# A change to a kernel

A Trainium2 kernel in raw Bass. Each change is traced through the code before it is run; then its result is given, and at the end why.

## The inputs

From the reference program:

~~~python
kernel_name = 'mk_flamingo_gated_d2_seqx_r8_112fb4'
~~~

The reference program's inputs, by name, type and shape:

~~~text
x: float32 [64, 64, 128]
ctx_1024: float32 [64, 64, 128]
g_xattn: float32 [2]
g_ffn: float32 [2]
L0_xattn_wq: float32 [128, 128]
L0_xattn_wk: float32 [128, 128]
L0_xattn_wv: float32 [128, 128]
L0_xattn_wo_w: float32 [128, 128]
L0_xattn_wo_b: float32 [128]
L0_ffn_gate_w: float32 [64, 128]
L0_ffn_gate_bias: float32 [64]
L0_ffn_Wg: float32 [64, 88, 128]
L0_ffn_Wu: float32 [64, 88, 128]
L0_ffn_Wd: float32 [64, 128, 88]
L0_ffn_Sg: float32 [176, 128]
L0_ffn_Su: float32 [176, 128]
L0_ffn_Sd: float32 [128, 176]
L1_xattn_W_q: float32 [128, 128]
L1_xattn_b_q: float32 [128]
L1_xattn_W_k: float32 [128, 128]
L1_xattn_b_k: float32 [128]
L1_xattn_W_v: float32 [128, 128]
L1_xattn_b_v: float32 [128]
L1_xattn_W_o: float32 [128, 128]
L1_xattn_b_o: float32 [128]
L1_ffn_Wg: float32 [128, 8]
L1_ffn_W1: float32 [8, 128, 512]
L1_ffn_b1: float32 [8, 512]
L1_ffn_W2: float32 [8, 512, 128]
L1_ffn_b2: float32 [8, 128]
~~~

## The kernel

This version passes the check below. Parts that the changes do not touch are left out, as marked.

~~~python
import numpy as np
from contextlib import ExitStack
import concourse.bass as bass
from concourse import mybir
ALU = mybir.AluOpType
ACT = mybir.ActivationFunctionType
AX = mybir.AxisListType
F32 = mybir.dt.float32
F32R = mybir.dt.float32r
BF16 = mybir.dt.bfloat16
I32 = mybir.dt.int32
U32 = mybir.dt.uint32
P = 128
BATCH, SEQ, D = 64, 64, 128
TOK = BATCH * SEQ
HEADS, HD = 16, 8
EPS = 1e-5
MASKED = -1e30
GB = 4
GTOK = GB * SEQ
GROUPS = TOK // GTOK
LAGS = 6
STEPS = GROUPS + LAGS - 1
FULL = GROUPS + 2
STRIPS = 4
VW = HD + 1
E0, I0, TOPG0 = 64, 88, 4
RSCALE = 2.5
WROW = 2 * I0 + P
TILES = TOK // P
TOPK0 = 8
HALVES = 2
HGROUPS = GROUPS // HALVES
# ... lines 34 to 41 stand in the diff
SHB = TILES // 2
HRTB = BLOCKS // NB
RTB = HALVES * HRTB
NBT = SHB + RTB
XR = 3
YR = 2
SHIFT_AT = HRTB + 4
PIECES = 4
SOONER = 11
EARLY_GROUPS = SOONER // 2
LATE_RING = 7
COMBINE_AT = [HRTB + 7 + t * 11 // 3 for t in range(SOONER)]
FILL_GATHERS = (7, 7, 8)
TABLES_AT = (6, 18)
LATER = 5
FIRST_SHIFT = 12
EARLY = 5
E1, F1 = 8, 512
SHARED = 176
ROUTED0 = E0 * I0
CHUNKS = ((ROUTED0 + SHARED) // P + 1, E1 * F1 // P)
CW = (3 * P, 2 * P)
PERIOD = 11 * P
TOPK1 = 2
FC = F1 // P
ROW1 = P + E1
W1C, W2C, W2B, W1E, W1ROW = F1 + FC, F1 + FC, 2 * F1 + FC, 2 * F1 + FC + P, 2 * F1 + FC + ROW1
BLOCKS1 = TOK // HALVES * TOPK1 // P + E1
HROWS1 = E1 * CAP + E1 * P
ROWS1 = HALVES * HROWS1
BATCHES1 = BLOCKS1 // NB
RT1 = HALVES * BATCHES1
NBLOCKS1 = HALVES * BLOCKS1
WRING = 4
FTILES = 4
LATE_Y = (1, 6)
PARTS = ((0, 2), (2, 8), (8, 16), (16, 24), (24, 32))
C_ID, C_JM, C_HM, C_COS, C_SIN, C_BAND, C_TRI, C_END = 0, 128, 130, 134, 198, 262, 326, 390
B_LE, B_LT, B_BASE, B_ROW, B_AT, B_OFF, B_SHIFT, B_END = 0, 128, 192, 320, 512, 896, 1024, 1152
K_BASE, K_AT, K_OFF, K_NUM, K_BACK, K_NONE, K_ONE, K_END = 0, 16, 96, 112, 114, 146, 154, 218
K_FILE = K_END + E1 * ROW1
def constants():
# ... lines 84 to 88 left out
    half = D // 2
# ... lines 90 to 100 left out
def spread_rows():
# ... lines 102 to 106 left out
    for h in range(HALVES):
        b[0, B_BASE + h * E0:B_BASE + (h + 1) * E0] = e * (CAP - P)
        b[1, B_BASE + h * E0:B_BASE + (h + 1) * E0] = e * P
        b[2, B_BASE + h * E0:B_BASE + (h + 1) * E0] = h * E0 * (CAP - P)
        b[3, B_BASE + h * E0:B_BASE + (h + 1) * E0] = h * (HROWS - E0 * (CAP - P))
        b[:, B_AT + h * BLOCKS:B_AT + (h + 1) * BLOCKS] = np.arange(BLOCKS) + h * HROWS // P
        b[:, B_OFF + h * E0:B_OFF + (h + 1) * E0] = (e * CAP + h * HROWS) * D
        b[:, B_SHIFT + h * E0:B_SHIFT + (h + 1) * E0] = h * BLOCKS * P - (e * CAP + h * HROWS)
    b[:, B_ROW:B_AT] = np.arange(BLOCKS)
    k = np.zeros((P, K_FILE), np.float32)
    e = np.arange(E1)
    for h in range(HALVES):
        mine = slice(h * E1, (h + 1) * E1)
        k[0, K_BASE:K_AT][mine] = e * (CAP - P)
        k[1, K_BASE:K_AT][mine] = e * P
        k[2, K_BASE:K_AT][mine] = h * E1 * (CAP - P)
        k[3, K_BASE:K_AT][mine] = h * (HROWS1 - E1 * (CAP - P))
        k[4, K_BASE:K_AT][mine] = -1
        k[:, K_AT + h * BLOCKS1:K_AT + (h + 1) * BLOCKS1] = np.arange(BLOCKS1) + h * HROWS1 // P
        k[:, K_OFF:K_NUM][:, mine] = (e * CAP + h * HROWS1) * ROW1
# ... lines 127 to 131 left out
    pads[:, :, D:] = (TOK * TOPK1 + (E1 + e) * P + row[:, None])[:, :, None]
    return b, k
def build(nc, A, out):
    x_dram = A["x"].rearrange("b s d -> (b s) d").rearrange("(t p) d -> p t d", p=P)
    out_dram = out.rearrange("b s d -> (b s) d").rearrange("(t p) d -> p t d", p=P)
    with ExitStack() as ctx:
# ... lines 138 to 141 left out
        bank = [ctx.enter_context(nc.psum_tensor(f"bank{i}", [P, 512], F32)) for i in range(8)]
        score = bank[0:4]
        w0, w1, w2, w3 = bank[4:8]
        xs = nc.dram_tensor("expert_rows", (ROWS, D), I32).ap()
        flat = xs.rearrange("r d -> (r d)")
        ys = nc.dram_tensor("expert_results", (HALVES * BLOCKS * P, D), I32).ap()
        xs1 = nc.dram_tensor("expert_rows1", (ROWS1, ROW1), I32).ap()
        flat1 = xs1.rearrange("r d -> (r d)")
        ys1 = nc.dram_tensor("expert_results1", (TOK * TOPK1 + 2 * E1 * P, D), I32).ap()
        x = sb("x", [P, TOK])
        xn2T = sb("xn2T", [P, TILES, ROW1])
        xn2all = xn2T[:, :, 0:D]
# ... lines 154 to 157 left out
        blk = sb("blk", [P, B_END])
        lei = sb("lei", [P, P], BF16)
        ones = sb("ones", [P, P], BF16)
        base = sb("base", [P, HALVES, E0], BF16)
        total = sb("total", [P, HALVES, E0], BF16)
        one = sb("one", [P, 2])
        zero = sb("zero", [P, ROW1])
# ... lines 165 to 180 left out
        yg1 = late_rows[:].rearrange("p u t k d -> p (u t k d)").rearrange("p (t k d) -> p t k d", k=TOPK1, d=D)
# ... lines 182 to 188 left out
        nblk = sb("nblk", [P, 4, HALVES])
        wtot = sb("wtot", [P, TILES])
        gates = sb("gates", [P, 4])
        tabT = sb("tails", [1, HALVES * E0], I32)
        nblkP = sb("nblkP", [E0, HALVES, P])
        shift_row = sb("shift_row", [P, HALVES, E0])
        blk1 = sb("blk1", [P, K_END])
        base1 = sb("base1", [P, HALVES, E1], BF16)
        total1 = sb("total1", [P, HALVES, E1], BF16)
# ... lines 198 to 203 left out
        nblk1 = sb("nblk1", [P, 4, HALVES])
        ends1 = sb("ends1", [E1, HALVES, BLOCKS1])
        tabs1 = sb("tabs1", [1, 2 * E1 + 2 * NBLOCKS1], I32)
        tabT1 = tabs1[:, 0:HALVES * E1]
# ... lines 208 to 246 left out
        tabs = sb("tabs", [P, 1024], I32)
        junk = sb("junk", [P, 2, TOPK0, E0])
        tabW, tabR = tabs[0:1, 0:HALVES * BLOCKS], tabs[0:1, 512:512 + HALVES * BLOCKS]
# ... lines 250 to 271 left out
        s_wexp, s_pad = sem("experts_loaded"), sem("pads_zeroed")
        s_tail, s_scat = [[sem(f"{n}{h}") for h in range(HALVES)] for n in ("tails_zeroed", "rows_scattered")]
# ... lines 274 to 288 left out
        s_cnt, s_nb, s_tab = sem("blocks_summed"), sem("blocks_known"), sem("tables")
# ... lines 290 to 299 left out
        def layer_semaphores(L):
            names = (
# ... lines 302 to 304 left out
                "at", "at_copied", "y", "resid", "stats2", "varp2", "rstd2", "neg2", "xn2", "x2t", "x2t_copied",
# ... lines 306 to 318 left out
        def table_part(n):
            return [(h, n - TABLES_AT[h]) for h in range(HALVES) if 0 <= n - TABLES_AT[h] < 4]
        def has_group(j):
            return [0 <= j - lag < GROUPS for lag in range(LAGS)]
        def registers(eng, table, at, n, top):
            _, values = nc.values_load_multi_w_load_instructions(
                table[:, at:at + n], engines=(eng.engine,), min_val=0, max_val=top,
                skip_runtime_bounds_check_because="the table holds clamped block numbers")
            return values
# ... lines 328 to 330 left out
        STORED = [[((h * HRTB - u + YR - 1) // YR) * 16 for u in range(YR)] for h in range(1, HALVES + 1)]
        GATHERED = [(HTILES // 4 + rounds(u)) * TOPK0 * 16 for u in range(YR)]
        SCATTERED = [[GATHERED[u] + ((h * BATCHES1 - u + YR - 1) // YR) * NB * 16 for u in range(YR)] for h in range(1, HALVES + 1)]
# ... lines 334 to 336 left out
        def _(sp):
# ... lines 338 to 355 left out
                    sp.dma_start(bcol[:, 2:3], A["L1_bv"].rearrange("(n a) -> n a", a=1)).then_inc(S["others"], 16)
                    sp.dma_start(bcol[:, 0:1], A["L1_bq"].rearrange("(n a) -> n a", a=1)).then_inc(S["others"], 16)
                    sp.dma_start(bcol[:, 1:2], A["L1_bk"].rearrange("(n a) -> n a", a=1)).then_inc(S["others"], 16)
            def load_x(part):
                t, end = PARTS[part]
                sp.dma_start(x[:, t * P:end * P].rearrange("p (t d) -> p t d", d=P), x_dram[:, t:end, :]).then_inc(s_x[part], 16)
            mixed = A["mix0"].rearrange("p (c w) -> p c w", w=CW[0])
            def load_piece(e, c, times, q, r, n):
                experts, chunks = slice(e, e + 16 * (times - 1) + 1, 16), slice(c, c + 11 * (times - 1) + 1, 11)
                for half in range(2):
                    sp.dma_start(wexp[:, experts, half * I0 + q:half * I0 + q + n], mixed[:, chunks, half * P + r:half * P + r + n]).then_inc(s_wexp, 16)
                sp.dma_start(wexp[q:q + n, experts, 2 * I0:WROW], mixed[r:r + n, chunks, 2 * P:3 * P]).then_inc(s_wexp, 16)
            def load_experts():
                starts = sorted(set(range(0, PERIOD, I0)) | set(range(0, PERIOD, P)))
                for n, (i, k) in enumerate(zip(starts, starts[1:] + [PERIOD])):
                    sp.wait_ge(layers[0]["vp"], n // 3 + 1)
                    load_piece(i // I0, i // P, 5 if k <= SHARED else 4, i % I0, i % P, k - i)
            def load_mixture():
                mixed1 = A["mix1"].rearrange("p (e c a n) -> p e c a n", e=E1, c=FC, a=2)
                for e in range(E1):
                    sp.wait_ge(layers[1]["vp"], e + 1)
                    for a, at in ((0, 0), (1, W2C)):
                        sp.dma_start(wx[:, e, at:at + F1].rearrange("p (c n) -> p c n", c=FC), mixed1[:, e, :, a, :]).then_inc(s_ffw, 16)
                sp.dma_start(wx[:, :, W1E:W1ROW], A["sel1"][:, K_ONE:K_END].rearrange("p (e n) -> p e n", e=E1)).then_inc(s_ffw, 16)
                sp.dma_start(wx[:, :, F1:F1 + FC], A["b1"].rearrange("p (e c) -> p e c", e=E1)).then_inc(s_ffw, 16)
                for e in range(E1):
                    sp.dma_start(wx[:, e, W2B:W1E], A["L1_ffn_b2"][e:e + 1, :].to_broadcast([P, P])).then_inc(s_ffw, 16)
            def zero_late_tails(h):
                sp.wait_ge(l_tab, (1, 4)[h])
                for e in range(0, E1, 4):
                    for at in registers(sp, tabT1, h * E1 + e, 4, (ROWS1 - E1 * P - P) * ROW1):
                        sp.dma_start(flat1[bass.ds(at, P * ROW1)].rearrange("(p d) -> p d", d=ROW1), zero[:].bitcast(I32)).then_inc(s_tail[h], 16)
            def load_late_rows(m):
                if m == 0:
                    sp.wait_ge(s_comb, TILES * TOPK0)
                if m >= XR:
                    sp.wait_ge(l_xt, m - XR + 1)
                    sp.wait_ge(s_norm, 4 * HALVES + 3 * (m - XR + 1))
                rows[m] = registers(sp, tabR1, m * NB, NB, (ROWS1 - P) * ROW1)
# ... lines 395 to 401 stand in the diff
                if m >= XR:
                    sp.wait_ge(b_xt, SHB + m - XR + 1)
                rows[m] = registers(sp, tabR, m * NB, NB, (ROWS - P) * D)
                for b in range(NB):
                    sp.dma_start(xg[:, m % XR, b, :].bitcast(I32), flat[bass.ds(rows[m][b], P * D)].rearrange("(p d) -> p d", d=D)).then_inc(s_load[m % XR], 16)
            def load_results(h):
                for u in range(YR):
                    sp.wait_ge(s_gath[u], SCATTERED[h][u])
                for q in range(HTILES // FTILES):
                    t = h * HTILES + q * FTILES
                    if h:
                        sp.wait_ge(l_comb, (q + 1) * FTILES * TOPK1)
                    sp.dma_start(yg1[:, q * FTILES:(q + 1) * FTILES, :, :].bitcast(I32),
                                 ys1[t * P * TOPK1:(t + FTILES) * P * TOPK1, :].rearrange("(t p k) d -> p t k d", p=P, k=TOPK1)).then_inc(results_back(q)[0], 16)
            def store_out(h):
                for t in range(h * HTILES, (h + 1) * HTILES, FTILES):
                    sp.wait_ge(l_comb, (t + FTILES) * TOPK1)
                    sp.dma_start(out_dram[:, t:t + FTILES, :],
                                 x[:, t * P:(t + FTILES) * P].rearrange("p (t d) -> p t d", d=P)).then_inc(s_out, 16)
            load_x(0)
            sp.dma_start(cst[:], A["cst"]).then_inc(s_const, 16)
            first_weights(0, layers[0])
            sp.dma_start(blk[:], A["sel0"]).then_inc(s_spread, 16)
            sp.dma_start(blk1[:], A["sel1"][:, 0:K_END]).then_inc(s_spread, 16)
            load_x(1)
            small(0, layers[0])
            for part in range(2, len(PARTS)):
                load_x(part)
# ... lines 430 to 445 stand in the diff
            sp.wait_ge(layers[0]["qp"], GROUPS)
            sp.wait_ge(s_tab, 3)
            for m in range(RTB):
                if m == HRTB:
                    sp.wait_ge(s_tail[1], E0 * 16)
                    sp.wait_ge(s_scat[1], HTILES * TOPK0 * 16)
                    sp.wait_ge(s_tab, 6)
                load_rows(m)
                if m == 4:
                    sp.wait_ge(s_tab, 4)
                if 4 <= m < 4 + E0 // 8:
                    for e in (0, 4):
                        zero_tails(E0 + (m - 4) * 8 + e, 4)
                if m == HRTB // 2:
                    sp.wait_ge(s_slot, GROUPS * 2)
                    first_weights(1, layers[1])
                    small(1, layers[1])
            load_mixture()
            for h in range(HALVES):
                zero_late_tails(h)
                sp.wait_ge(l_tab, (3, 6)[h])
                sp.wait_ge(s_tail[h], (E0 + E1) * 16)
                sp.wait_ge(s_scat[h], HTILES * (TOPK0 + TOPK1) * 16)
                for m in range(h * BATCHES1, (h + 1) * BATCHES1):
                    load_late_rows(m)
                    if m == BATCHES1 + 5:
                        load_results(0)
            store_out(0)
            load_results(1)
            store_out(1)
            sp.wait_ge(s_out, TILES // FTILES * 16)
        N_FIRST, N_OTHERS = 3 * 16, 6 * 16
        N_MIX = (2 * E1 + 2 + E1) * 16
        N_EXP = 26 * 3 * 16
        @block.tensor
        def _(pe):
            ident = cst[:, C_ID:C_ID + P]
            def attention(L):
                S = layers[L]
                pe.wait_ge(s_setup, 5)
                pe.wait_ge(S["weights"], (L + 1) * N_FIRST)
                if L:
                    pe.wait_ge(S["others"], N_OTHERS)
                    pe.matmul(w2[:, 384:512], bcol[:, 2:3].to_broadcast([P, P]), wo[:], start=True, stop=True).then_inc(s_once, 1)
# ... lines 490 to 492 left out
                def step(j, f, m, v, b, r, k, piece=""):
# ... lines 494 to 528 left out
                    def values(u):
# ... lines 530 to 534 left out
                        for pair in range(4):
                            h = u * 4 + pair % 2 * 2
                            at = pair // 2 * 8 * VW + (u % 2 * 4 + pair % 2 * 2) * VW
                            for b2 in range(2):
                                mm = pe.matmul(w2[b2 * SEQ:(b2 + 1) * SEQ, at:at + 2 * VW],
# ... lines 540 to 572 left out
                    def back_attn():
# ... lines 574 to 581 left out
                        mm.then_inc(S["at"], 1)
# ... lines 583 to 623 left out
                        if piece == "out": back_out()
                        if piece == "turn": back_turn()
                        if piece == "logits": back_logits()
                        if piece == "rank": rank_rows()
                        return
                    if v: turn(0)
                    if r: back_turn()
                    if m: scores()
                    if r: back_logits()
                    if f: project_v()
                    if v: values(0); turn(1)
                    if b: back_attn()
                    if m: shift(0)
                    if f: turn_x()
                    if b: back_out()
                    if v: values(1); turn(2)
                    if m: shift(1)
                    if f: project_k()
                    if v: values(2); turn(3)
                    if m: shift(2)
                    if f: project_q()
                    if k: rank_rows()
                    if v: values(3)
                    if m: shift(3)
                slots(step, FULL)
                return step
            def late_tables(h, part, w):
                if part == 0:
                    pe.wait_ge(l_cum, (h + 1) * HGROUPS)
                    return pe.matmul(w[0:E1, 0:1], total1[:, h, :], ones[:, 0:1], start=True, stop=True, skip_group_check=True)
                if part == 1:
                    pe.wait_ge(l_nb, h * 5 + 4)
                    return pe.matmul(w[0:E1, 1:2], blk[0:E1, B_LE:B_LE + E1], nblk1[0:E1, 2, h:h + 1], start=True, stop=True, skip_group_check=True)
                pe.wait_ge(l_nb, h * 5 + 5)
                pe.matmul(w[0:1, 192:192 + BLOCKS1], one[0:E1, 0:1], ends1[:, h, :], start=True, stop=True, skip_group_check=True)
                return pe.matmul(w[0:1, 256:256 + BLOCKS1], nblk1[0:E1, 3, h:h + 1], ends1[:, h, :], start=True, stop=True, skip_group_check=True)
            def block_tables(h, part):
                mine = slice(h * BLOCKS, (h + 1) * BLOCKS)
                if part == 0:
# ... lines 663 to 673 stand in the diff
                    mm = pe.matmul(w2[0:1, mine], nblk[0:E0, 3, h:h + 1], work2[0:E0, 0, mine], start=True, stop=True, skip_group_check=True)
                mm.then_inc(s_cnt, 1)
            def experts(step):
                S = layers[0]
                pe.wait_ge(s_wexp, N_EXP)
                pe.wait_ge(S["probs"], GROUPS * 4)
                pe.wait_ge(S["pt_copied"], GROUPS * 4)
                pe.wait_ge(S["o_done"], GROUPS * 2)
                ident = cst[:, C_ID:C_ID + P]
                offsets = {}
                def turn_rows(n):
                    m = n - SHB
                    if m >= 0:
                        pe.wait_ge(s_load[m % XR], (m // XR + 1) * NB * 16)
                    if n > 1:
                        pe.wait_ge(b_xtc, n - 1)
                    for b in range(NB if m >= 0 else 2):
                        mm = pe.transpose(bank[n % 2][:, b * P:(b + 1) * P], xg[:, m % XR, b, :] if m >= 0 else xn2all[:, 2 * n + b, :], ident)
                    mm.then_inc(b_xt, 1)
                def gate_up(n):
                    m = n - SHB
                    pe.wait_ge(b_xtc, n + 1)
                    if m in (0, HRTB):
                        pe.wait_ge(s_tab, (2, 5)[m // HRTB])
                    if m >= 0:
                        offsets[m] = registers(pe, tabW, m * NB, NB, (E0 - 1) * WROW)
                    if n == SHB + 1:
                        pe.wait_ge(s_key, GROUPS)
                        pe.wait_ge(b_yc, SHB - 1)
                    for h in range(2):
                        if 0 < n <= SHB:
                            pe.wait_ge(b_h, 2 * (n - 1) + h + 1)
                        elif n > SHB + 1:
                            pe.wait_ge(b_h, 2 * (n - 2) + h + 1)
                        out = bank[(2 + 2 * (n % 2) if m >= 0 else 2) + h]
                        if m < 0:
                            mm = pe.matmul(out[:, 0:4 * I0], xgT[:, n % 2, h, :], wexp[:, E0:E0 + 2, 0:2 * I0], start=True, stop=True)
                        else:
                            for b in range(2):
                                mm = pe.matmul(out[:, b * 2 * I0:(b + 1) * 2 * I0], xgT[:, n % 2, 2 * h + b, :],
                                               wflat[:, bass.ds(offsets[m][2 * h + b], 2 * I0)], start=True, stop=True, skip_group_check=True)
                        mm.then_inc(b_gu, 1)
                def turn_hidden(n):
                    pe.wait_ge(b_h, 2 * n + 2)
                    for h, part in table_part(n - 1):
                        pe.wait_ge((s_nb, s_nb, s_tab, s_tab)[part], h * 6 + (1, 6)[part] if part < 2 else (part, 3 + part)[h])
                    if n:
                        pe.wait_ge(b_htc, n)
                    for b in range(NB):
                        mm = pe.transpose(bank[6][0:I0, b * P:(b + 1) * P], hm[:, n % 2, b, :], ident)
                    mm.then_inc(b_ht, 1)
                def down(n):
                    m = n - SHB
                    pe.wait_ge(b_htc, n + 1)
                    if n:
                        pe.wait_ge(b_yc, n)
                    if n == SHB - 1:
                        pe.wait_ge(S["lg_read"], GROUPS)
                    for b in range(NB):
                        if m < 0:
                            mm = pe.matmul(bank[4 if n < SHB - 1 else 7][:, b // 2 * P:(b // 2 + 1) * P], hT[0:I0, n % 2, b, :],
                                           wexp[0:I0, E0 + b % 2, 2 * I0:WROW], start=b % 2 == 0, stop=b % 2 == 1, skip_group_check=True)
                        else:
                            mm = pe.matmul(bank[7][:, b * P:(b + 1) * P], hT[0:I0, n % 2, b, :],
                                           wflat[0:I0, bass.ds(offsets[m][b] + 2 * I0, P)], start=True, stop=True, skip_group_check=True)
                    mm.then_inc(b_y, 1)
                turn_rows(0)
                gate_up(0)
                turn_rows(1)
                for n in range(NBT + 1):
                    if n + 1 < NBT: gate_up(n + 1)
                    if n + 2 < NBT: turn_rows(n + 2)
                    if n < NBT: turn_hidden(n)
                    if n: down(n - 1)
                    for h, part in table_part(n):
                        pe.wait_ge(b_htc, n + 1)
                        block_tables(h, part)
                    if n == 0: step(FULL, *has_group(FULL), "attn"); step(FULL, *has_group(FULL), "turn")
                    if n == 1: step(FULL, *has_group(FULL), "out"); step(FULL, *has_group(FULL), "logits")
                    if n == 3: step(FULL, *has_group(FULL), "rank")
                    if n == 5: step(FULL + 1, *has_group(FULL + 1), "turn"); step(FULL + 1, *has_group(FULL + 1), "rank")
                    if n == 6: step(FULL + 1, *has_group(FULL + 1), "logits")
                    if n == 10: step(FULL + 2, *has_group(FULL + 2), "rank")
            def late_experts(step):
                S = layers[1]
                pe.wait_ge(s_ffw, N_MIX)
                pe.wait_ge(l_tab, 3)
                pe.wait_ge(S["probs"], GROUPS * 4)
# ... lines 762 to 765 left out
                def turn_rows(m):
# ... lines 767 to 769 left out
                    for b in range(NB):
                        mm = pe.transpose(bank[0][:, b * P:(b + 1) * P], xg1[:, m % XR, b, 0:D], ident)
                    mm.then_inc(l_xt, 1)
                def up(i):
                    m = i // NB
                    if i % NB == 0:
                        pe.wait_ge(l_xtc, m + 1)
                        offsets[m] = registers(pe, tabW1, m * NB, NB, (E1 - 1) * W1ROW)
# ... lines 778 to 817 left out
        def _(act):
            def attention(L):
# ... lines 820 to 830 left out
                def step(j, f, m, v, b, r, k, piece=""):
# ... lines 832 to 855 left out
                    def copy_attn():
                        act.wait_ge(S["at"], B + 1)
# ... lines 858 to 934 left out
            def experts(step):
# ... lines 936 to 952 left out
                def store_rows(m):
                    act.wait_ge(b_yc, SHB + m + 1)
                    act.dma_start(ys[m * NB * P:(m + 1) * NB * P, :].rearrange("(b p) d -> p b d", p=P), yb[:, m % YR, :, :].bitcast(I32)).then_inc(s_store[m % YR], 16)
# ... lines 956 to 998 left out
        def _(dve):
# ... lines 1000 to 1007 left out
            dve.memset(zero[:, 0:D], 0.0)
            def constants_spread():
                dve.wait_ge(s_spread, 32)
                dve.tensor_copy(lei[:], blk[:, B_LE:B_LE + P]).then_inc(s_setup, 1)
                dve.tensor_copy(zero[:, D:ROW1], blk1[:, K_NONE:K_ONE]).then_inc(s_setup, 1)
                dve.tensor_copy(base1[:].rearrange("p h e -> p (h e)"), blk1[:, K_BASE:K_AT])
                dve.tensor_copy(base[:].rearrange("p h e -> p (h e)"), blk[:, B_BASE:B_ROW]).then_inc(s_setup, 1)
            dve.tensor_copy(vm[:].rearrange("p a b h x -> p (a b h) x")[:, :, HD].rearrange("p (n t) -> p n t", t=2),
                            cst[:, C_JM:C_JM + 2].unsqueeze(1).to_broadcast([P, 3 * GB * HEADS // 2, 2]))
            def attention(L):
                S = layers[L]
                E = (E0, E1)[L]
                def split_row():
                    at = L * 9
                    for i in range(3):
                        dve.wait_ge(s_row, at + 2 * i + 1)
                        a = dve.tensor_copy(row_part[:, i, :], row_f[:])
                        a.then_inc(s_row, 1)
                        if i < 2:
                            dve.wait_ge(s_row, at + 2 * i + 2)
                            a = dve.tensor_tensor(row_f[:], row_f[:], row_part[:, i, :], ALU.subtract)
                            a.then_inc(s_row, 1)
                    dve.wait_ge(s_row, at + 6)
                    dve.tensor_scalar(row_sum[:], row_part[:, 0, :], cst[:, C_ID:C_ID + 1], None, ALU.mult).then_inc(s_row, 1)
                    for i in (1, 2):
                        dve.wait_ge(s_row, at + 6 + i)
                        dve.scalar_tensor_tensor(row_sum[:], row_part[:, i, :], cst[:, C_ID + i:C_ID + i + 1], row_sum[:], ALU.mult, ALU.add).then_inc(s_row, 1)
                if L:
                    dve.wait_ge(S["others"], N_OTHERS)
                    dve.wait_ge(s_once, 2)
                    dve.tensor_tensor(row_f[:], w2[:, 384:512], brow[:, 0, :], ALU.add).then_inc(s_row, 1)
                dve.tensor_scalar(bk4[:], cst[:, C_HM:C_HM + 4], bcol[:, 1:2] if L else 0.0, None, ALU.mult).then_inc(S["prep"], 1)
# ... lines 1040 to 1048 left out
                def part_neg(part):
                    dve.wait_ge(S["rstd"], part * 2 + 2)
                    tiles = slice(*PARTS[part])
                    dve.scalar_tensor_tensor(nm[:, tiles], mv[:, tiles, 0], -1.0, rs[:, tiles], ALU.mult, ALU.mult).then_inc(S["neg"], 1)
                def part_stats(part):
                    norm_stats(part, PARTS[part][0], PARTS[part][1] - PARTS[part][0])
                def step(j, f, m, v, b, r, k, piece=""):
# ... lines 1056 to 1060 left out
                    def outs(q):
                        dve.wait_ge(S["op"], V * 4 + q * 2 + 2)
                        o = w2[:, 0:16 * VW].rearrange("p (t h x) -> p t h x", t=2, x=VW)
                        dve.reciprocal(rden[:], o[:, :, :, HD]).then_inc(S["rden"], 1)
                        dve.wait_ge(S["rden"], V * 2 + q + 1)
                        dve.tensor_tensor(on[:, V % 2, :, 64 * q:64 * q + 64].rearrange("p t (h d) -> p t h d", d=HD),
                                          o[:, :, :, 0:HD], rden[:].unsqueeze(3).to_broadcast([P, 2, 8, HD]),
                                          ALU.mult).then_inc(S["o_done"], 1)
                    def rotate(n, ready, read, added, out):
                        dve.wait_ge(ready, F + 1)
                        for h in range(2):
                            a = dve.tensor_tensor(rope[:, 2 * n + h, :].rearrange("p (b s) -> p b s", s=SEQ),
                                                  w0[:, h * GTOK:(h + 1) * GTOK].rearrange("p (b s) -> p b s", s=SEQ),
                                                  cst[:, C_COS + 64 * h:C_COS + 64 * h + 64].unsqueeze(1).to_broadcast([P, GB, 64]),
                                                  ALU.mult)
# ... lines 1076 to 1083 left out
                    def residual():
                        if L == 0 and B == 0:
                            dve.wait_ge(s_once, 1)
                            dve.tensor_scalar(gscale[:], gates[:, 2:3], RSCALE, None, ALU.mult)
                        dve.wait_ge(S["y"], B + 1)
                        xt = x[:, B * GTOK:(B + 1) * GTOK]
                        dve.scalar_tensor_tensor(xt, w1[:, 0:GTOK], gates[:, L:L + 1], xt, ALU.mult, ALU.add).then_inc(S["resid"], 1)
# ... lines 1091 to 1098 left out
                    def norm2_neg():
# ... lines 1100 to 1102 left out
                        dve.scalar_tensor_tensor(nm2[:], mv2[:, :, 0], -1.0, rs2[:], ALU.mult, ALU.mult).then_inc(S["neg2"], 1)
# ... lines 1104 to 1130 left out
                    def ranks(n):
# ... lines 1132 to 1141 left out
                        elif n == 1:
                            a = dve.scalar_tensor_tensor(e.rearrange("p (t n) -> p t n", t=2), d.rearrange("p (t n) -> p t n", t=2), 0.0,
                                                         cst[:, C_TRI:C_END].unsqueeze(1).to_broadcast([P, 2, 64]), ALU.is_equal, ALU.mult)
# ... lines 1145 to 1149 left out
                    def keep_groups():
                        dve.wait_ge(S["route"], R * 5 + 5)
                        dve.scalar_tensor_tensor(masked[:].rearrange("p (g e) -> p g e", e=8), rank[:].unsqueeze(2).to_broadcast([P, 16, 8]),
                                                 float(TOPG0), choice[:].rearrange("p (g e) -> p g e", e=8), ALU.is_lt, ALU.mult).then_inc(S["chain"], 1)
# ... lines 1154 to 1163 left out
                    def pick_three():
# ... lines 1165 to 1169 left out
                        dve.scalar_tensor_tensor(wst[:, R * 2:R * 2 + 2, :].rearrange("p t e -> p (t e)"), rest[:], MASKED * 0.5, sc[:],
                                                 ALU.is_lt, ALU.mult)
                    def count_rows():
# ... lines 1173 to 1177 left out
                        with nc.allow_low_precision(reason="each sum is a whole number of at most 16"):
# ... lines 1179 to 1182 left out
                    def choose(n):
# ... lines 1184 to 1188 left out
                        if n == 0:
# ... lines 1190 to 1193 left out
                            dve.tensor_tensor(xn2T[:, R * 2:R * 2 + 2, D:ROW1], ranked,
                                              blk1[:, K_BACK + R * 2:K_BACK + R * 2 + 2].unsqueeze(2).to_broadcast([P, 2, E1]), ALU.add)
                            dve.tensor_scalar(masks1[:, R % 4, 0:2, :], ranked, float(TOPK1), None, ALU.is_lt).then_inc(l_mask, 1)
                            a = dve.tensor_tensor(one_hot, ranked.unsqueeze(2).to_broadcast([P, 2, TOPK1, E1]),
                                                  blk1[:, K_NUM:K_BACK].unsqueeze(1).unsqueeze(3).to_broadcast([P, 2, TOPK1, E1]), ALU.is_equal)
                        elif n == 1:
                            dve.wait_ge(S["a2v"], R + 1)
                            a = dve.tensor_tensor(parts, one_hot, sc[:, 0:2 * E1].rearrange("p (t e) -> p t e", e=E1).unsqueeze(2).to_broadcast([P, 2, TOPK1, E1]),
                                                  ALU.mult)
# ... lines 1203 to 1208 left out
                        else:
                            a = dve.scalar_tensor_tensor(weights, weights, gates[:, 3:4], wsum[:].unsqueeze(2).to_broadcast([P, 2, TOPK1]), ALU.mult, ALU.mult)
                        a.then_inc(S["chain"], 1)
                    def count_late_rows():
# ... lines 1213 to 1217 left out
                        with nc.allow_low_precision(reason="each sum is a whole number of at most 16"):
# ... lines 1219 to 1222 left out
                    def slot_late_rows(n):
                        spots = picked[:, 2:4, :, :]
                        if n == 0:
                            dve.wait_ge(l_rank, K + 1)
                            if K % HGROUPS == HGROUPS - 1:
                                tails = slice(K // HGROUPS * E1, (K // HGROUPS + 1) * E1)
                                dve.scalar_tensor_tensor(tabT1[:, tails], w1[0:1, 0:E1], float(ROW1), blk1[0:1, K_OFF + tails.start:K_OFF + tails.stop],
                                                         ALU.mult, ALU.add).then_inc(l_tab, 1)
                            if K:
                                dve.wait_ge(l_slot, K * 2)
                            dve.tensor_tensor(spots, chosen[:, K * 2:K * 2 + 2, :, :],
                                              w1[:, 384:384 + 2 * E1].rearrange("p (t e) -> p t e", e=E1).unsqueeze(2).to_broadcast([P, 2, TOPK1, E1]),
                                              ALU.mult).then_inc(l_place, 1)
# ... lines 1236 to 1242 left out
                    def key_rows():
                        dve.wait_ge(s_rank, K + 1)
                        if K % HGROUPS == HGROUPS - 1:
                            tails = slice(K // HGROUPS * E0, (K // HGROUPS + 1) * E0)
                            dve.scalar_tensor_tensor(tabT[:, tails], w1[0:1, 0:E0], float(D), blk[0:1, B_OFF + tails.start:B_OFF + tails.stop],
                                                     ALU.mult, ALU.add).then_inc(s_tab, 1)
                        dve.tensor_tensor(key[:, K * 2:K * 2 + 2, :], w1[:, 384:512].rearrange("p (t e) -> p t e", e=E0),
                                          masks[:, K % 4, 0:2, :], ALU.mult).then_inc(s_key, 1)
# ... lines 1251 to 1313 left out
                        if b: residual()
                        if m: max_rows(3)
                        if b: norm2_neg()
                        if r: choose(0); count_late_rows()
                        if f: bias_queries()
                        if r: choose(1); choose(2)
                        if k: slot_late_rows(0)
                        if r: choose(3)
                        if v: outs(1)
                        if k: slot_late_rows(1)
                        if r: choose(4); choose(5)
                        if EARLY_GROUPS <= j + 1 < GROUPS: late_neg(j + 1)
                        for t in range(SOONER + 1, TILES):
                            if combined_at(t) == j: combine(t)
                if L == 0:
                    part_stats(0)
                    part_neg(0)
                    part_stats(1)
                    constants_spread()
                    part_neg(1)
                slots(step, FULL)
                return step
            def late_tables(h, part, w):
                at = h * 5
                if part == 0:
                    n = [nblk1[0:E1, i, h:h + 1] for i in range(4)]
                    dve.tensor_scalar(n[0], w[0:E1, 0:1], P / 2 - 0.5, 1.0 / P, ALU.add, ALU.mult).then_inc(l_nb, 1)
                    dve.wait_ge(l_nb, at + 1)
                    dve.tensor_scalar(n[1], n[0], ROUND, None, ALU.add).then_inc(l_nb, 1)
                    dve.wait_ge(l_nb, at + 2)
                    dve.tensor_scalar(n[2], n[1], -ROUND, None, ALU.add).then_inc(l_nb, 1)
                    dve.wait_ge(l_nb, at + 3)
                    dve.tensor_scalar(n[3], n[2], -float(P * ROW1), float(CAP * ROW1), ALU.mult, ALU.add).then_inc(l_nb, 1)
                elif part == 1:
                    dve.tensor_scalar(ends1[:, h, :], blk[0:E1, B_ROW:B_ROW + BLOCKS1], w[0:E1, 1:2], None, ALU.is_ge).then_inc(l_nb, 1)
                else:
                    mine = slice(h * BLOCKS1, (h + 1) * BLOCKS1)
                    dve.tensor_scalar(tabW1[:, mine], w[0:1, 192:192 + BLOCKS1], float(E1 - 1), float(W1ROW), ALU.min, ALU.mult).then_inc(l_tab, 1)
                    dve.scalar_tensor_tensor(tabR1[:, mine], blk1[0:1, K_AT + mine.start:K_AT + mine.stop], float(P * ROW1), w[0:1, 256:256 + BLOCKS1],
# ... lines 1353 to 1359 stand in the diff
                    dve.wait_ge(s_nb, at + 1)
                    dve.tensor_scalar(nblk[0:E0, 1, one_half], nblk[0:E0, 0, one_half], ROUND, None, ALU.add).then_inc(s_nb, 1)
                    dve.wait_ge(s_nb, at + 2)
                    dve.tensor_scalar(nblk[0:E0, 2, one_half], nblk[0:E0, 1, one_half], -ROUND, None, ALU.add).then_inc(s_nb, 1)
                    dve.wait_ge(s_nb, at + 3)
                    dve.tensor_copy(nblkP[:, h, :], nblk[0:E0, 2, one_half].to_broadcast([E0, P])).then_inc(s_nb, 1)
                    dve.tensor_scalar(nblk[0:E0, 3, one_half], nblk[0:E0, 2, one_half], -float(P * D), float(CAP * D), ALU.mult, ALU.add).then_inc(s_nb, 1)
                elif part == 1:
                    dve.scalar_tensor_tensor(shift_row[:, h, :], w2[:, 128 + h * E0:128 + (h + 1) * E0], float(P), blk[:, B_SHIFT + ours.start:B_SHIFT + ours.stop],
                                             ALU.mult, ALU.add).then_inc(s_shift, 1)
                    dve.tensor_scalar(work2[0:E0, 0, mine], blk[0:E0, B_ROW:B_AT], w2[0:E0, 4 + h:5 + h], None, ALU.is_ge).then_inc(s_nb, 1)
# ... lines 1371 to 1377 stand in the diff
                        dve.wait_ge(b_act, 2 * n + h + 1)
                        if h == 0 and n > 1:
                            dve.wait_ge(b_ht, n - 1)
                        dve.tensor_tensor(hm[:, n % 2, 2 * h:2 * h + 2, :], hs[:, n % 2, 2 * h:2 * h + 2, :],
                                          bank[(2 + 2 * (n % 2) if n >= SHB else 2) + h][:, 0:4 * I0].rearrange("p (b g i) -> p b g i", b=2, g=2)[:, :, 1, :],
                                          ALU.mult).then_inc(b_h, 1)
                def copy_hidden(n):
                    dve.wait_ge(b_ht, n + 1)
                    if n > 1:
                        dve.wait_ge(b_y, n - 1)
                    dve.tensor_copy(hT[0:I0, n % 2, :, :].rearrange("p b n -> p (b n)"), bank[6][0:I0, :]).then_inc(b_htc, 1)
                def add_shared(n):
                    dve.wait_ge(b_y, n + 1)
                    xt = x[:, n * 2 * P:(n + 1) * 2 * P]
                    dve.scalar_tensor_tensor(xt, bank[4 if n < SHB - 1 else 7][:, 0:2 * P], gates[:, 2:3], xt, ALU.mult, ALU.add).then_inc(b_yc, 1)
                def shift_keys(h, part):
                    tiles = slice(h * HTILES, (h + 1) * HTILES)
                    mine, moved = key[:, tiles, :], work2[:].rearrange("p a n -> p (a n)").rearrange("p (t e) -> p t e", e=E0)
                    at = 1 + h * 5
                    if part == 0:
                        dve.wait_ge(s_shift, at)
                        dve.scalar_tensor_tensor(moved, mine, 0.0, shift_row[:, h, :].unsqueeze(1).to_broadcast([P, HTILES, E0]),
                                                 ALU.is_gt, ALU.mult).then_inc(s_shift, 1)
                        dve.wait_ge(s_shift, at + 1)
                        dve.tensor_tensor(moved, moved, mine, ALU.add).then_inc(s_shift, 1)
                    elif part < 3:
                        dve.wait_ge(s_shift, at + 2)
                        for t in range((part - 1) * HTILES // 2, part * HTILES // 2):
                            a = dve.max(top8y[:, t, :], moved[:, t, :])
                        if part == 2:
                            a.then_inc(s_shift, 1)
                    else:
                        dve.wait_ge(s_shift, at + 3)
                        dve.wait_ge(s_scat[h], HTILES * TOPK0 * 16)
                        dve.tensor_scalar(slot[:, tiles, :], top8y[:], -1.0, None, ALU.add).then_inc(s_shift, 1)
                def pick_weights(t):
                    found = junk[:, t % 2, :, :]
                    if t > 1:
                        dve.wait_ge(s_wk, (t - 1) * 3)
# ... lines 1417 to 1419 left out
                    dve.tensor_tensor(found, found, wst[:, t, :].unsqueeze(1).to_broadcast([P, TOPK0, E0]), ALU.mult).then_inc(s_wk, 1)
                    dve.wait_ge(s_wk, t * 3 + 2)
                    dve.tensor_reduce(wk[:, t, :], found, AX.X, ALU.add).then_inc(s_wk, 1)
                def scale_weights(h):
                    tiles = slice(h * HTILES, (h + 1) * HTILES)
                    sums, mine = wtot[:, tiles], wk[:, tiles, :]
                    dve.wait_ge(s_wk, (h + 1) * HTILES * 3)
                    dve.tensor_reduce(sums, mine, AX.X, ALU.add).then_inc(s_norm, 1)
# ... lines 1428 to 1432 left out
                    dve.scalar_tensor_tensor(mine, mine, gscale[:, 0:1], sums.unsqueeze(2).to_broadcast([P, HTILES, TOPK0]),
                                             ALU.mult, ALU.mult).then_inc(s_norm, 1)
# ... lines 1435 to 1483 left out
            def late_neg(g):
# ... lines 1485 to 1487 left out
                dve.scalar_tensor_tensor(nm[:, tiles], mv[:, tiles, 0], -1.0, rs[:, tiles], ALU.mult, ALU.mult).then_inc(S["neg"], 1)
# ... lines 1489 to 1491 left out
            def combine_part(t, part):
# ... lines 1493 to 1497 left out
                for k in range(part * 2, part * 2 + 2):
                    if k:
                        dve.wait_ge(s_comb, t * TOPK0 + k)
                    dve.scalar_tensor_tensor(xt, rows[:, k, :], wk[:, t, k:k + 1], xt, ALU.mult, ALU.add).then_inc(s_comb, 1)
            def late_experts(step):
                offsets = {}
                def copy_weights(i):
# ... lines 1505 to 1509 left out
                    if b == 0:
                        offsets[m] = registers(dve, tabW1, m * NB, NB, (E1 - 1) * W1ROW)
# ... lines 1512 to 1521 left out
                def find_back(m):
                    own = picked[:, 8:10, :, :].rearrange("p t k e -> p (t k) e")
                    done = 4 * HALVES + 3 * m
# ... lines 1525 to 1527 left out
                    for b in range(NB):
                        a = dve.tensor_tensor(own[:, b, :], xg1[:, m % XR, b, D:ROW1], wxflat[:, bass.ds(offsets[m][b] + W1E, E1)], ALU.mult)
# ... lines 1530 to 1534 left out
                def combine(t):
# ... lines 1536 to 1539 left out
                    for k in range(TOPK1):
                        if k:
                            dve.wait_ge(l_comb, t * TOPK1 + k)
                        dve.scalar_tensor_tensor(xt, yg1[:, t % HTILES, k, :], wk1[:, t, k:k + 1], xt, ALU.mult, ALU.add).then_inc(l_comb, 1)
# ... lines 1544 to 1570 left out
        def _(pool):
            def scatter(i):
# ... lines 1573 to 1575 left out
                pool.indirect_dma_start(xs, bass.IndirectOffsetOnAxis(ap=slot[:, t, k:k + 1], axis=0),
                                        xn2all[:, t, :].bitcast(I32), None).then_inc(s_scat[g // HGROUPS], 16)
            def gather(i):
# ... lines 1579 to 1593 left out
                pool.indirect_dma_start(rows[:, k, :].bitcast(I32), None, ys,
                                        bass.IndirectOffsetOnAxis(ap=slot[:, t, k:k + 1], axis=0)).then_inc(ready, 16)
            def scatter_late(i):
# ... lines 1597 to 1599 left out
                pool.indirect_dma_start(xs1, bass.IndirectOffsetOnAxis(ap=slot1[:, t, k:k + 1], axis=0),
                                        xn2T[:, t, :].bitcast(I32), None).then_inc(s_scat[t // HTILES], 16)
            def send_back(m):
                pool.wait_ge(s_norm, 4 * HALVES + 3 * (m + 1))
# ... lines 1604 to 1606 left out
                for b in range(NB):
                    i = m * NB + b
                    pool.indirect_dma_start(ys1, bass.IndirectOffsetOnAxis(ap=back[:, i:i + 1], axis=0),
                                            yb1[:, m % YR, b, :].bitcast(I32), None).then_inc(s_gath[m % YR], 16)
# ... lines 1611 to 1670 left out
def kernel(**inputs):
    import concourse.bacc as _bacc
    from concourse.bass_utils import run_bass_kernel_spmd as _run
    I = {k: np.asarray(v) for k, v in inputs.items()}
# ... lines 1675 to 1677 left out
    a["ctxT"] = np.repeat(I["ctx_1024"].transpose(2, 0, 1)[:, :, None], 2, axis=2).reshape(D, 2 * TOK)
# ... lines 1679 to 1690 left out
    gate, up, down = np.zeros((3, rows, D), np.float32)
    gate[:ROUTED0], up[:ROUTED0] = I["L0_ffn_Wg"].reshape(ROUTED0, D), I["L0_ffn_Wu"].reshape(ROUTED0, D)
    gate[ROUTED0:ROUTED0 + SHARED], up[ROUTED0:ROUTED0 + SHARED] = I["L0_ffn_Sg"], I["L0_ffn_Su"]
    down[:ROUTED0] = I["L0_ffn_Wd"].transpose(0, 2, 1).reshape(ROUTED0, D)
    down[ROUTED0:ROUTED0 + SHARED] = I["L0_ffn_Sd"].T
    turned = [w.reshape(CHUNKS[0], P, D).transpose(2, 0, 1) for w in (gate, up)]
    a["mix0"] = np.concatenate(turned + [down.reshape(CHUNKS[0], P, D).transpose(1, 0, 2)], axis=2).reshape(P, -1)
    w1 = I["L1_ffn_W1"].transpose(1, 0, 2).reshape(D, CHUNKS[1], P)
    w2 = I["L1_ffn_W2"].reshape(CHUNKS[1], P, D).transpose(1, 0, 2)
    a["mix1"] = np.concatenate([w1, w2], axis=2).reshape(P, -1)
# ... lines 1701 to 1707 left out
    out = nc.dram_tensor("out_0", (BATCH, SEQ, D), F32, kind="ExternalOutput").ap()
# ... lines 1709 to 1711 left out
~~~

## The check

Each version is built for the chip and then run in the instruction-level simulator with its race detector on. The run must end, and the outputs must be finite and agree with the reference within bounds. A version can fail by a data race, a semaphore race, a deadlock, NaN or inf, wrong values, a read of memory that it has not written, or a refusal by the build. The simulator fills memory that was never written with NaN and refuses most reads of bytes that still belong to an earlier tile.

## Change 1, to the kernel above

~~~diff
--- before.py
+++ after.py
@@ -34,8 +34,7 @@
 HTILES = TILES // HALVES
 CAP = TOK // HALVES + P
 BLOCKS = TOK // HALVES * TOPK0 // P + E0
-DUMMIES = E0
-HROWS = E0 * CAP + DUMMIES * P
+HROWS = E0 * CAP + P
 ROWS = HALVES * HROWS
 ROUND = 12582912.0
 NB = 4
@@ -395,7 +394,7 @@
                 for b in range(NB):
                     sp.dma_start(xg1[:, m % XR, b, :].bitcast(I32), flat1[bass.ds(rows[m][b], P * ROW1)].rearrange("(p d) -> p d", d=ROW1)).then_inc(s_load[m % XR], 16)
             def zero_tails(first_tail, n):
-                for at in registers(sp, tabT, first_tail, n, (ROWS - DUMMIES * P - P) * D):
+                for at in registers(sp, tabT, first_tail, n, (ROWS - 2 * P) * D):
                     sp.dma_start(flat[bass.ds(at, P * D)].rearrange("(p d) -> p d", d=D), zero[:, 0:D].bitcast(I32)).then_inc(s_tail[first_tail // E0], 16)
             rows = {}
             def load_rows(m):
@@ -430,16 +429,15 @@
             load_experts()
             sp.wait_ge(s_setup, 7)
             for h in range(HALVES):
-                for i in range(DUMMIES):
-                    at = h * HROWS + E0 * CAP + i * P
-                    sp.dma_start(xs[at:at + P, :], zero[:, 0:D].bitcast(I32)).then_inc(s_pad, 16)
+                at = h * HROWS + E0 * CAP
+                sp.dma_start(xs[at:at + P, :], zero[:, 0:D].bitcast(I32)).then_inc(s_pad, 16)
                 at = h * HROWS1 + E1 * CAP
                 sp.dma_start(xs1[at:at + E1 * P, :].rearrange("(e p) w -> p e w", p=P),
                              A["sel1"][:, K_END:K_FILE].rearrange("p (e w) -> p e w", e=E1).bitcast(I32)).then_inc(s_pad, 16)
             sp.wait_ge(s_tab, 1)
             for e in range(0, E0, 4):
                 zero_tails(e, 4)
-            sp.wait_ge(s_pad, HALVES * (DUMMIES + 1) * 16)
+            sp.wait_ge(s_pad, HALVES * 2 * 16)
             sp.wait_ge(s_tail[0], E0 * 16)
             sp.wait_ge(s_scat[0], HTILES * TOPK0 * 16)
             sp.wait_ge(layers[0]["vp"], GROUPS)
@@ -663,11 +661,11 @@
                     pe.wait_ge(s_cum, (h + 1) * HGROUPS)
                     mm = pe.matmul(w2[0:E0, h:h + 1], total[:, h, :], ones[:, 0:1], start=True, stop=True, skip_group_check=True)
                 elif part == 1:
-                    pe.wait_ge(s_nb, h * 6 + 5)
+                    pe.wait_ge(s_nb, h * 7 + 5)
                     pe.matmul(w2[0:E0, 4 + h:5 + h], blk[0:E0, B_LE:B_LE + E0], nblk[0:E0, 2, h:h + 1], start=True, stop=True, skip_group_check=True)
                     mm = pe.matmul(w2[:, 128 + h * E0:128 + (h + 1) * E0], nblkP[:, h, :], blk[0:E0, B_LT:B_BASE], start=True, stop=True, skip_group_check=True)
                 elif part == 2:
-                    pe.wait_ge(s_nb, h * 6 + 6)
+                    pe.wait_ge(s_nb, h * 7 + 6)
                     mm = pe.matmul(w2[0:1, mine], one[0:E0, 0:1], work2[0:E0, 0, mine], start=True, stop=True, skip_group_check=True)
                 else:
                     pe.wait_ge(s_tab, (2, 5)[h])
@@ -1353,7 +1351,7 @@
                                              ALU.mult, ALU.add).then_inc(l_tab, 1)
             def block_tables(h, part):
                 one_half, mine, ours = slice(h, h + 1), slice(h * BLOCKS, (h + 1) * BLOCKS), slice(h * E0, (h + 1) * E0)
-                at = h * 6
+                at = h * 7
                 dve.wait_ge(s_cnt, h * 4 + part + 1)
                 if part == 0:
                     dve.tensor_scalar(nblk[0:E0, 0, one_half], w2[0:E0, one_half], P / 2 - 0.5, 1.0 / P, ALU.add, ALU.mult).then_inc(s_nb, 1)
@@ -1371,7 +1369,9 @@
                 elif part == 2:
                     dve.tensor_scalar(tabW[:, mine], w2[0:1, mine], float(E0 - 1), float(WROW), ALU.min, ALU.mult).then_inc(s_tab, 1)
                 else:
-                    dve.scalar_tensor_tensor(tabR[:, mine], blk[0:1, B_AT + mine.start:B_AT + mine.stop], float(P * D), w2[0:1, mine], ALU.mult, ALU.add).then_inc(s_tab, 1)
+                    dve.scalar_tensor_tensor(tabR[:, mine], blk[0:1, B_AT + mine.start:B_AT + mine.stop], float(P * D), w2[0:1, mine], ALU.mult, ALU.add).then_inc(s_nb, 1)
+                    dve.wait_ge(s_nb, at + 7)
+                    dve.tensor_scalar(tabR[:, mine], tabR[:, mine], float((h * HROWS + E0 * CAP) * D), None, ALU.min).then_inc(s_tab, 1)
             def experts(step):
                 def hidden(n):
                     for h in range(2):
~~~

### Trace

1. The diff, hunk by hunk.
- Constants: `DUMMIES` goes, `HROWS = E0 * CAP + P`; `ROWS` shrinks, and with it `expert_rows` in DRAM; values in the tables built in `spread_rows` change with `HROWS`.
- `zero_tails`: the register bound becomes `(ROWS - 2 * P) * D`.
- SP pads: one zero block per half instead of 64; the `s_pad` target becomes `HALVES * 2 * 16`.
- PE `block_tables`: the `s_nb` waits go from a stride of 6 to 7 per half.
- DVE `block_tables`: `at = h * 7`.
- DVE part 3: the write of `tabR` now increments `s_nb`; an added wait and an in-place `ALU.min` increment `s_tab`.

2. Sizes. CAP = 2048 + 128 = 2176 and E0·CAP = 139264, so HROWS = 139392 and ROWS = 278784. BLOCKS = 2048·8/128 + 64 = 192. HROWS/P = 1089, a whole number, so `B_AT` for half 1 starts at 1089. Row 3 of `base` is stored in BF16: HROWS − 64·2048 = 8320 = 8192 + 128. BF16 spacing from 8192 is 64, so 8320 is exact. The other rows are e·2048, e·128 and 131072, each with at most six significant bits. No rounding enters the slots.

3. Can a tail zeroing pass its bound or hit the pad block? The latest tail is expert 63 of half 1 with count 2048: HROWS + 63·2176 + 2048 = 278528 = ROWS − 256. That equals the new bound, and its 128 rows end at ROWS − 128, where the pad begins. In bounds and disjoint.

4. Pads. Per half there is one `xs` DMA and one `xs1` DMA: 2·2·16 = 64 on `s_pad`, and the wait is 64. The count agrees and still precedes every `load_rows`.

5. Dummy blocks. There are at least 128 real blocks per half, so up to 64 trailing ones. Past the last end, the old formula gives E0·CAP + i·128 rows, i = 0..63, plus h·HROWS. The min turns each into h·HROWS + E0·CAP, the zeroed block. The last real block starts lower, so it is untouched. The largest value is (139392 + 139264)·128 = 35667968, above 2^24 but a multiple of 128, hence exact in fp32 and through the I32 table. The bound `(ROWS - P) * D` equals exactly that value. Several loads reading one zero block do not conflict, and `ys` is stored at its own block index.

6. The new DVE pair. The first instruction writes `tabR` from `w2[0:1, mine]` and increments `s_nb`; the wait at `at + 7` then orders the in-place read. Count for half 0: part 0 gives 1, 2, 3, 4 (`nblkP`), 5 (`nblk` index 3), part 1 gives 6, part 3 gives 7. Half 1 gives 8 to 12, then 13, then 14. The internal waits at 8, 9, 10 and 14 match. PE waits 5 and 6, then 12 and 13: `nblk`/`nblkP` complete and `work2` written. `s_tab` still moves one per part 2 and one per part 3, so SP's 3 and 6 come after the min. No cycle appears here.

7. Who else waits on `s_nb`? `turn_hidden` does, and it is not in the diff: `h * 6 + (1, 6)[part] if part < 2`. This wait guards PSUM bank 6: `w0, w1, w2, w3 = bank[4:8]` makes `w2` bank 6, and `turn_hidden` transposes into `bank[6][0:I0, ...]`, 88 partitions and columns 0 to 511.
- Half 0: thresholds 1 and 6, still the first `nblk` write and the `work2` write. These hold.
- Half 1, part 0 runs at n = 18. The following `turn_hidden(19)` waits for 7. Before the change, 7 was the read of `w2[0:E0, 1:2]`. Now 7 is the `tabR` write of half 0, made around n = 9, and the needed read is number 8. The wait passes at once.
- Half 1, part 1 runs at n = 19. `turn_hidden(20)` waits for 12. The reads of `w2[:, 192:256]` and `w2[0:E0, 5:6]` end with increment 13; 12 is the last of part 0. That wait does not cover them either.

8. Does another wait of `turn_hidden(19)` order it behind the DVE read? `pe.wait_ge(b_h, 40)` is met by `hidden(19)`, whose inputs come from `gate_up(19)`, issued in iteration 18 before the table matmul. `b_htc >= 19` concerns the copy for n = 18, which PE already awaited before the table matmul. `down(18)` comes after `turn_hidden(19)`. Only DVE program order placing `block_tables(1, 0)` ahead of `hidden(19)` could supply the order. The DVE loop is among the lines left out. The printed semaphores alone give none: the dedicated guard has gone stale while its sibling waits in `block_tables` moved to stride 7.

9. Consequence. PE may transpose into bank 6 while DVE has yet to read, or is reading, the half-1 block counts in the same bank and quadrants. The Trainium skill's PSUM page says that a TensorE write and a VectorE access to one bank and quadrant at once raise a collision, and asks for a semaphore by bank. If the overwrite came first, the counts would also be wrong, but the unordered pair is reported before values are compared. `s_nb` has DVE as its only incrementer, in order, so there is no semaphore race.

10. Weighing. Layout, clamp, pads, bounds and DVE counts all close. The stale `h * 6` in `turn_hidden` leaves the bank 6 reads of half 1, parts 0 and 1, without their guard. The forecast is a data race on bank 6, with the reservation that the unseen DVE order could happen to cover it.

Verdict before the run: it fails with a data race (chance of passing: 33 in 100).

### Result

The version failed with a data race.

~~~text
PsumBankConflict: PSUM bank conflict (core 0): PE WRITE(bank6) and the earlier DVE READ(bank6) both use PSUM bank 6, partitions 0-31, and nothing orders them: the earlier instruction is DVE instruction #1103 and engine PE is only synchronized with DVE instructions through #1102.
Prior Instruction I-23382 : DVE TensorScalarPtr wait:S[blocks_summed]>=5 out=[dt.float32@nblk_set+1:[[8, 64], [1, 1]]] in=[dt.float32@bank6_set+1:[[512, 64], [1, 1]], 63.5, 0.0078125] op0=AluOpType.add reverse0=False op1=AluOpType.mult reverse1=False apply_transpose=False is_tensor_scalar_addr=False is_scalar_tensor_tensor=False is_tensor_tensor_scan=False negate_second_output=False  update:S[blocks_known]++1
Current Instruction I-6304 :  PE Matmult wait:S[blk_ht_copied]>=19 out=[dt.float32@bank6_set:[[512, 88], [1, 128]]] in=[dt.float32@cst_set:[[390, 128], [1, 128]], dt.float32@arena_set+3616:[[6144, 128], [1, 88]]] start_tensor_calc=True stop_tensor_calc=True is_transpose=True tile_size=(128, 128) tile_position=(0, 0) 
~~~

## Trying a fix

Step 7 found this fault. The message's PE transpose, waiting for `blk_ht_copied` >= 19, is `turn_hidden(19)`; DVE #1103, waiting for `blocks_summed` >= 5, is the half-1 count read that makes `s_nb` 8. The stale `h * 6` asks for 7, and for 12 where part 1 needs 13.

~~~diff
--- before.py
+++ after.py
@@ -715,5 +715,5 @@
                     pe.wait_ge(b_h, 2 * n + 2)
                     for h, part in table_part(n - 1):
-                        pe.wait_ge((s_nb, s_nb, s_tab, s_tab)[part], h * 6 + (1, 6)[part] if part < 2 else (part, 3 + part)[h])
+                        pe.wait_ge((s_nb, s_nb, s_tab, s_tab)[part], h * 7 + (1, 6)[part] if part < 2 else (part, 3 + part)[h])
                     if n:
                         pe.wait_ge(b_htc, n)
~~~

With stride 7 the waits become 8 and 13, the increments of the half-1 count read and of the half-1 read of `w2[0:E0, 5:6]`, so both bank 6 reads precede the transposes. Half 0 keeps 1 and 6. Parts 2 and 3 wait on `s_tab`, whose order still covers the `tabR` read. Both reads stood ahead of the same transposes before the change, so a deadlock is unlikely. A left-out wait on `s_nb` or `s_pad` is the remaining risk. Chance of passing: 90 in 100.

The patched version passed the check.

The patched version passed in the simulator; it was not run on a chip. The patch cures the fault: the transposes again wait for the half-1 reads of bank 6 in parts 0 and 1, as before the change. It adds no more order than that and gives up no part of the change. The 13 for part 1 was not tested apart from the 8, so the run does not prove it alone. No other printed wait on `s_nb` needs mending.

## Why change 1 failed

The PSUM page of the Trainium skill supplies the rule: a PE write and a DVE access to one bank and quadrant need an order between them. In the passing kernel half 0 ended at 6, so the first increment of half 1 was the read that the guard wanted. A chip is exposed too: the page says that such an overlap raises `PSUM_COLLISION` and mostly gives readers wrong data.

The trace in hindsight. The forecast was right. Step 7 decided it, and its thresholds recount correctly. Step 8 holds for the other printed waits. It left the DVE loop open, and step 10 kept a reservation about it; the message settles both, since it finds nothing that orders the pair. The message confirms the part 0 read. The part 1 exposure at `turn_hidden(20)` was not reported, and the patched version's wait covers it. The passing run also supports the sizes, pads, clamp and counts of steps 2 to 6, in the simulator.

To carry over. When a change adds an increment to a counting semaphore inside a repeated section, recompute every wait on that semaphore, including those in other functions that guard reuse of a PSUM bank, not only the waits beside the new increment.
